# Reordering of the first-phase pipeline: split first activation load, per-tile normalise signals, and rank and slot work moved later on the tensor, vector and GpSimd engines

A Trainium2 kernel in raw Bass, reviewed for correctness before it was run.

## The reference

~~~python
import numpy as np
import jax
import jax.numpy as jnp
def _softmax(x, axis=-1):
    return jax.nn.softmax(x, axis=axis)
def _gelu(x):
    return jax.nn.gelu(x, approximate=True)
def _silu(x):
    return jax.nn.silu(x)
def _sigmoid(x):
    return jax.nn.sigmoid(x)
def _layernorm(x, axis=-1, eps=1e-05):
    m = jnp.mean(x, axis=axis, keepdims=True)
    v = jnp.var(x, axis=axis, keepdims=True)
    return (x - m) / jnp.sqrt(v + eps)
def _scatter_add(tgt, idx, src, axis=0):
    return tgt.at[idx].add(src)
def _segment_sum(src, seg, n):
    return jax.ops.segment_sum(src, seg, n)
kernel_name = 'mk_recurrent_d1_jaxref_r2_c3c93b'
def setup_inputs(seed: int=0):
    np.random.seed(seed)
    _w = jnp.asarray
    def _L0_attn_setup():
        import jax, jax.numpy as jnp
        import numpy as np
        B, S, D, O = (8, 1024, 512, 512)
        key = jax.random.key(seed)
        k_in, k_a, k_bc = jax.random.split(key, 3)
        inputs = jax.random.normal(k_in, (B, S, D), dtype=jnp.float32)
        A = jax.random.uniform(k_a, (D,), minval=-0.99, maxval=0.99, dtype=jnp.float32)
        BC = jax.random.normal(k_bc, (D, O), dtype=jnp.float32) / D
        return {'inputs': inputs, 'A': A, 'BC': BC}
    _L0_attn_in = _L0_attn_setup()
    def _L0_ffn_setup():
        import jax, jax.numpy as jnp
        import numpy as np
        B, S, H, E = (2, 4096, 512, 8)
        SCALE = 0.5
        key = jax.random.key(seed)
        k1, k2 = jax.random.split(key)
        x = jax.random.normal(k1, (B, S, H), dtype=jnp.float32)
        gate_w = jax.random.normal(k2, (E, H), dtype=jnp.float32) * 0.02
        coeff = SCALE * (1.0 + 0.05 * jnp.arange(E, dtype=jnp.float32))
        expert_w = coeff[:, None, None] * jnp.eye(H, dtype=jnp.float32)
        return {'x': x, 'gate_w': gate_w, 'expert_w': expert_w}
    _L0_ffn_in = _L0_ffn_setup()
    _d = {'L0_attn_inputs': _L0_attn_in['inputs'], 'L0_attn_A': _L0_attn_in['A'], 'L0_attn_BC': _L0_attn_in['BC'], 'L0_ffn_gate_w': _L0_ffn_in['gate_w'], 'L0_ffn_expert_w': _L0_ffn_in['expert_w']}
    _x0 = _d['L0_attn_inputs']
    _d['L0_attn_inputs'] = jax.random.normal(jax.random.fold_in(jax.random.key(seed), 1), (4, 2048, 512), dtype=_x0.dtype)
    del _x0
    return _d
def reference(L0_attn_inputs, L0_attn_A, L0_attn_BC, L0_ffn_gate_w, L0_ffn_expert_w):
    def _L0_attn_ref(inputs, A, BC):
        import jax, jax.numpy as jnp
        import numpy as np
        B, S, D, O = (8, 1024, 512, 512)
        x_tfirst = jnp.swapaxes(inputs, 0, 1)
        def step(h, x_t):
            h = h * A + x_t
            return (h, h)
        h0 = jnp.zeros((inputs.shape[0], A.shape[0]), dtype=inputs.dtype)
        _, hs = jax.lax.scan(step, h0, x_tfirst)
        out = jnp.einsum('sbd,do->bso', hs, BC)
        return out
    def _L0_ffn_ref(x, gate_w, expert_w):
        import jax, jax.numpy as jnp
        import numpy as np
        B, S, H, E = (2, 4096, 512, 8)
        SCALE = 0.5
        scores = jnp.einsum('bsh,eh->bse', x, gate_w)
        chosen = jnp.argmax(scores, axis=-1)
        onehot = jax.nn.one_hot(chosen, gate_w.shape[0], dtype=x.dtype)
        expert_out = jnp.einsum('bsh,efh->bsef', x, expert_w)
        return x + jnp.einsum('bsef,bse->bsf', expert_out, onehot)
    x = L0_attn_inputs
    xn = _layernorm(x, axis=-1)
    s = _L0_attn_ref(xn, L0_attn_A, L0_attn_BC)
    g = _silu(_L0_ffn_ref(xn, L0_ffn_gate_w, L0_ffn_expert_w))
    x = x + s * g
    return x
_drawn_inputs = setup_inputs
def setup_inputs(seed=0):
    import zlib
    import numpy as np
    out = dict(_drawn_inputs(seed))
    spreads = {}
    factors = {}
    for name, (base, spread) in spreads.items():
        noise = np.random.default_rng([zlib.crc32(name.encode()), seed]).standard_normal(out[name].shape)
        drawn = base * np.exp(spread * noise) if base else spread * noise
        out[name] = jnp.asarray(drawn.astype(out[name].dtype))
    for name, factor in factors.items():
        out[name] = (out[name] * factor).astype(out[name].dtype)
    return out
~~~

## The kernel before

This version passed the check below.

Parts that the change does not touch are left out, as marked.

~~~python
from contextlib import ExitStack
import numpy as np
import concourse.bass as bass
from concourse import mybir
ALU = mybir.AluOpType
ACT = mybir.ActivationFunctionType
AX = mybir.AxisListType
F32 = mybir.dt.float32
F32R = mybir.dt.float32r
BF16 = mybir.dt.bfloat16
I32 = mybir.dt.int32
P = 128
EPS = 1e-5
def bass_recurrent_routed(nc, x_in, a_in, bc_in, gate_in, expert_in, out):
    BATCH, SEQ, D = x_in.shape
    E = gate_in.shape[0]
    O = bc_in.shape[1]
    TOKENS = BATCH * SEQ
    CH = D // P
    TPG = 2
    GT = TPG * P
    GROUPS = TOKENS // GT
    GPB = SEQ // GT
    BLOCKS = E * CH
    TILES = TOKENS // P + E - 1
    XR = 4
    WR = 2
    RR = 6
    OR = 3
    LOOPS = TILES // RR - 1
    ROW = D + O + 2
    TROWS = E * TOKENS // P + P
    LATE = 2
    LAST = (GROUPS - 1) % 2
    EMPTY = TOKENS
    assert D == O and BLOCKS == GROUPS and CH == 4 and WR == 2 and GPB % 4 == 0 and GROUPS % 4 == 0
    rows = nc.dram_tensor("token_rows", (TOKENS, ROW), F32).ap()
    table = nc.dram_tensor("slot_table", (TROWS, P), I32).ap()
# ... lines 39 to 44 left out
    with ExitStack() as ctx:
        def sb(name, shape, dt):
            return ctx.enter_context(nc.sbuf_tensor(name, shape, dt))
        def sem(name):
            return ctx.enter_context(nc.semaphore(name))
# ... lines 50 to 57 left out
        SIZES = {"x": XR * TPG * D, "hs": 2 * CH * GT, "s": 2 * TPG * (O + 2), "w": WR * D}
# ... lines 59 to 125 left out
        def bank(name, n=1):
            return ctx.enter_context(nc.psum_tensor(name, [P, n, 512], F32))
# ... lines 128 to 132 left out
        score_ps = ps_gate[:, 0, 0:TPG * 2 * E].rearrange("p (t e) -> p t e", t=TPG)
        rank_ps = ps_gate[:, 0, 32:32 + TPG * E].rearrange("p (t e) -> p t e", t=TPG)
        gate_ps = ps_gate[:, 0, 64:64 + CH * E].rearrange("p (c e) -> p c e", c=CH)
        count_ps = ps_gate[:, 0, 96:96 + E]
        slot_ps = ps_gate[:, 0, 128:128 + P]
        part_ps = ps_gate[0:2 * E, 0, 256:256 + GT]
        w_ps = ps_w[:, 0, :]
        x2_ps = [ps_xt[:, v, :] for v in range(2)]
        z_ps = [ps_s[:, v, :] for v in range(2)]
        g_ps = [ps_s[:, 2 + v, :] for v in range(2)]
        x_loaded = [sem(f"x_loaded{v}") for v in range(XR)]
        x_copied = sem("x_copied")
        s_stored = [sem(f"s_stored{v}") for v in range(2)]
        a_loaded = sem("a_loaded")
        bc_loaded = sem("bc_loaded")
        gate_loaded = sem("gate_loaded")
        w_loaded = [sem(f"w_loaded{v}") for v in range(WR)]
        table_empty = sem("table_empty")
        id_stored = [sem(f"id_stored{u}") for u in range(4)]
        blk_loaded = sem("blk_loaded")
        row_loaded = [sem(f"row_loaded{u}") for u in range(RR)]
# ... lines 154 to 167 left out
        shift_ready = sem("shift_ready")
        xn_ready = sem("xn_ready")
        xt_done = sem("xt_done")
        xnt_tail = sem("xnt_tail")
# ... lines 172 to 210 left out
        block = ctx.enter_context(nc.Block())
        def rounds(U, it, c, ring):
            return (U // ring) * it + c // ring
        def wait(engine, semaphore, count):
            if not (isinstance(count, int) and count <= 0):
                engine.wait_ge(semaphore, count)
        @block.sync
        def _(sp):
            def load_x(it, c):
                nc.sync.dma_start(x_sb[:, c % XR], x_g[4 * it + c]).then_inc(x_loaded[c % XR], 16)
            def next_x(it, c):
                sp.wait_ge(xt_done, 4 * it + c + 1)
                load_x(it, c + XR)
            def copy_x(it, c):
                nc.sync.dma_start(rows_g[4 * it + c][:, :, 0:D], x_g[4 * it + c]).then_inc(x_copied, 16)
            def store_s(it, c):
                sp.wait_ge(s_taken, TPG * (4 * it + c + 1))
                sp.wait_ge(mv_taken, 4 * it + c + 1)
                nc.sync.dma_start(rows_g[4 * it + c][:, :, D:ROW], s_out[:, c % 2]).then_inc(s_stored[c % 2], 16)
            def load_w(it, c):
                wait(sp, wt_done, 4 * it + c - WR + 1)
                nc.sync.dma_start(w_stage[:, c % WR], w_e[it + c // CH, c % CH]).then_inc(w_loaded[c % WR], 16)
            load_x(0, 0)
            nc.sync.dma_start(gate_raw, gate_in).then_inc(gate_loaded, 16)
            with nc.allow_non_contiguous_dma(reason="512 decay factors, once"):
                nc.sync.dma_start(a_col[:, :], a_in.rearrange("(c p) -> p c", p=P)).then_inc(a_loaded, 16)
            load_x(0, 1)
            nc.sync.dma_start(bc_raw, bc_in.rearrange("(c p) o -> p c o", p=P)).then_inc(bc_loaded, 16)
            load_x(0, 2)
            for c in range(WR):
                load_w(0, c)
            sp.wait_ge(empty_ready, 1)
            nc.sync.dma_start(table.rearrange("(p r) q -> p (r q)", p=P), empty_ids).then_inc(table_empty, 16)
            sp.wait_ge(table_empty, 16)
            load_x(0, XR - 1)
            with sp.Fori(0, GROUPS // 4 - 1) as it:
                for c in range(4):
                    next_x(it, c)
# ... lines 249 to 259 left out
            for t in range(TPG):
                sp.wait_ge(s_taken, TPG * (GROUPS - 1) + t + 1)
                nc.sync.dma_start(rows_g[GROUPS - 1][:, t, D:ROW], s_out[:, LAST, t]).then_inc(s_stored[LAST], 16)
        @block.gpsimd
        def _(pool):
# ... lines 265 to 272 left out
            nc.gpsimd.iota(prio[:, :, :], [[0, TPG], [-1, E]], base=E, channel_multiplier=0,
                           allow_small_or_imprecise_dtypes=True).then_inc(const_ready, 1)
            nc.gpsimd.iota(e_base[:, :, :], [[0, TPG], [TOKENS // P, E]], base=0, channel_multiplier=0,
                           allow_small_or_imprecise_dtypes=True).then_inc(const_ready, 1)
            nc.gpsimd.iota(j_col[:, :], [[0, 1]], base=0, channel_multiplier=1,
                           allow_small_or_imprecise_dtypes=True).then_inc(const_ready, 1)
            nc.gpsimd.iota(j_row[:, :], [[1, TILES]], base=0, channel_multiplier=0,
                           allow_small_or_imprecise_dtypes=True).then_inc(const_ready, 1)
            nc.gpsimd.iota(token_id[:, :, :], [[GT, 4], [P, TPG]], base=-4 * GT,
                           channel_multiplier=1).then_inc(const_ready, 1)
# ... lines 283 to 288 left out
            def add_identity(it, c):
                w = w_stage[:, c % WR, c % CH]
                pool.wait_ge(w_loaded[c % WR], 16 * (rounds(4, it, c, WR) + 1))
                nc.gpsimd.tensor_tensor(w, w, ident[:, :], ALU.add).then_inc(w_ready, 1)
            def count(it, c):
                pool.wait_ge(onehot_ready, 4 * it + c + 1)
                wait(pool, rank_done, 4 * it + c)
                wait(pool, seen_ready, 4 * it + c)
                nc.gpsimd.tensor_tensor(seen[:, (c + 1) % 2], seen[:, c % 2], onehot[:, c % 2],
                                        ALU.add).then_inc(seen_ready, 1)
            def low_part(it, c):
                pool.wait_ge(hi_done, 4 * it + c + 1)
                wait(pool, s_done, TPG * (4 * it + c - 1))
                nc.gpsimd.tensor_tensor(hs_lo[c % 2], hs[:, c % 2], hs_hi[c % 2],
                                        ALU.subtract).then_inc(lo_done, 1)
            def scatter_ids(it, c):
                u = c % 4
                wait(pool, id_stored[u], 32 * rounds(4, it, c, 4))
                nc.gpsimd.tensor_tensor(token_id[:, u], token_id[:, u], id_step[:, :], ALU.add).then_inc(id_ready, 1)
                pool.wait_ge(table_empty, 16)
                pool.wait_ge(id_ready, 4 * it + c + 1)
                pool.wait_ge(slot_ready, 4 * it + c + 1)
                for t in range(TPG):
                    nc.gpsimd.indirect_dma_start(
                        out=table_flat, out_offset=bass.IndirectOffsetOnAxis(ap=slot_id[:, u, t:t + 1], axis=0),
                        in_=token_id[:, u, t:t + 1], in_offset=None,
                        bounds_check=E * TOKENS - 1, oob_is_err=False).then_inc(id_stored[u], 16)
            add_identity(0, 0)
            pool.wait_ge(bc_hi_done, 1)
            nc.gpsimd.tensor_tensor(bc_lo[:, CH // 2:], bc_raw[:, CH // 2:], bc_hi[:, CH // 2:],
                                    ALU.subtract).then_inc(bc_lo_done, 1)
            low_part(0, 0)
            add_identity(0, 1)
            def group(it, c, left=2):
                count(it, c)
                scatter_ids(it, c)
                if left >= 1:
                    low_part(it, c + 1)
                if left >= 2:
                    add_identity(it, c + 2)
            for c in range(4):
                group(0, c)
            with pool.Fori(1, GROUPS // 4 - 1) as it:
                for c in range(4):
                    group(it, c)
            for c in range(GROUPS - 4, GROUPS):
                group(0, c, left=GROUPS - 1 - c)
            for u in range(4):
                pool.wait_ge(id_stored[u], 32 * (GROUPS // 4))
            pool.wait_ge(blk_row_ready, 1)
            nc.gpsimd.indirect_dma_start(
                out=blk_i, out_offset=None, in_=table,
                in_offset=bass.IndirectOffsetOnAxis(ap=blk_row[:, 0:1], axis=0),
                bounds_check=TROWS - 1, oob_is_err=False).then_inc(blk_loaded, 16)
            def gather(it, c):
                u = c % RR
# ... lines 345 to 347 left out
                pool.wait_ge(x_copied, 16 * GROUPS)
                if isinstance(it, int) and n < RR:
                    pool.wait_ge(slot_tok_ready, 1)
                    tok = slot_tok[:, n:n + 1]
                else:
                    pool.wait_ge(tok_in_ready, n - RR + 1)
                    pool.wait_ge(o_ready, n - RR + 1)
                    tok = tok_in[:, u]
                nc.gpsimd.indirect_dma_start(
                    out=row_sb[:, u], out_offset=None, in_=rows,
                    in_offset=bass.IndirectOffsetOnAxis(ap=tok, axis=0),
                    bounds_check=TOKENS - 1, oob_is_err=False).then_inc(row_loaded[u], 16)
            def scatter(it, c):
                u = c % OR
# ... lines 362 to 367 left out
                nc.gpsimd.indirect_dma_start(
                    out=out_flat, out_offset=bass.IndirectOffsetOnAxis(ap=tok_out[:, u], axis=0),
                    in_=o_sb[:, u], in_offset=None,
                    bounds_check=TOKENS - 1, oob_is_err=False).then_inc(out_stored[u], 16)
            for v in range(2):
                pool.wait_ge(s_stored[v], 16 * (GROUPS // 2 + (TPG - 1 if v == LAST else 0)))
            for c in range(RR):
                gather(0, c)
            with pool.Fori(0, LOOPS) as it:
                for c in range(RR):
                    scatter(it, c)
# ... lines 379 to 386 left out
        def _(act):
            def root(it, c):
                act.wait_ge(var_ready, 4 * it + c + 1)
                wait(act, shift_ready, 4 * it + c)
                nc.scalar.activation(std2[:, :], mv[:, c % 4, :, 1], ACT.Sqrt, bias=eps_col[:, 0:1],
                                     scale=4.0).then_inc(std_ready, 1)
            def normalise(it, c, t):
                if t == 0:
                    act.wait_ge(shift_ready, 4 * it + c + 1)
                xt = x_sb[:, c % XR, t]
                last = nc.scalar.activation(xt, xt, ACT.Identity, bias=shift[:, c % 2, t:t + 1],
                                            scale=mv[:, c % 4, t, 1:2])
                if t == TPG - 1:
                    last.then_inc(xn_ready, 1)
            def copy_tail(it, c):
                act.wait_ge(xt_done, 4 * it + c + 1)
                wait(act, part_done, 4 * it + c)
                nc.scalar.copy(xnt_hi[:, CH // 2:], xt_ps[:, CH // 2:]).then_inc(xnt_tail, 1)
            def copy_head(it, c):
                act.wait_ge(scan_done, CH * (4 * it + c) + CH // 2)
                nc.scalar.copy(xnt_hi[:, :CH // 2], xt_ps[:, :CH // 2]).then_inc(xnt_head, 1)
            def copy_parts(it, c):
                act.wait_ge(part_done, 4 * it + c + 1)
                wait(act, score_done, 4 * it + c)
                nc.scalar.copy(score_sb[:, :], part_ps).then_inc(part_copied, 1)
            def high_part(it, c):
                act.wait_ge(scan_done, CH * (4 * it + c + 1))
# ... lines 414 to 418 left out
            def take_s(it, c):
                v = c % 2
                wait(act, s_stored[v], 16 * rounds(4, it, c, 2))
                nc.scalar.copy(s_out[:, v, :, O:O + 2], mv[:, c % 4]).then_inc(mv_taken, 1)
                for t in range(TPG):
                    act.wait_ge(s_done, TPG * (4 * it + c) + t + 1)
# ... lines 425 to 441 left out
            root(0, 2)
            def group(it, c, left=3, back=True):
                if left >= LATE:
                    block_high(it, c)
# ... lines 446 to 480 left out
            def ids_in(it, c):
                wait(act, row_loaded[c % RR], 16 * rounds(RR, it, c, RR))
                nc.scalar.copy(tok_in[:, c % RR], slot_tok[:, bass.ds(RR * it + c, 1)]).then_inc(tok_in_ready, 1)
            def ids_out(it, c):
                wait(act, out_stored[c % OR], 16 * rounds(RR, it, c, OR))
                nc.scalar.copy(tok_out[:, c % OR], slot_tok[:, bass.ds(RR * it + c, 1)]).then_inc(tok_out_ready, 1)
            def tile(it, c, ahead=True):
                silu(it, c)
                high_x2(it, c + 2)
                ids_out(it, c)
                if ahead:
                    ids_in(it, c + RR)
            act.wait_ge(slot_tok_ready, 1)
            high_x2(0, 0)
            high_x2(0, 1)
            for c in range(RR):
                tile(0, c)
            with act.Fori(1, LOOPS) as it:
                for c in range(RR):
                    tile(it, c)
            for c in range(RR * LOOPS, TILES - 2):
                tile(0, c, ahead=c + RR < TILES)
            for c in range(TILES - 2, TILES):
                silu(0, c)
                ids_out(0, c)
        @block.vector
        def _(dve):
            U = GPB
            def statistics(it, c):
                dve.wait_ge(x_loaded[c % XR], 16 * (rounds(U, it, c, XR) + 1))
                for t in range(TPG):
                    last = nc.vector.bn_stats(stats[:, t, :], x_sb[:, c % XR, t])
                last.then_inc(stats_done, 1)
            def variance(it, c):
                for t in range(TPG):
                    last = nc.vector.bn_aggr(mv[:, c % 4, t], stats[:, t, :])
                last.then_inc(var_ready, 1)
            def scan(it, c):
                n = U * it + c
                v = c % 2
                dve.wait_ge(xt_done, n + 1)
                wait(dve, lo_done, n - 1)
                wait(dve, scan_done, CH * n)
                for k in range(CH):
                    if k == CH // 2:
                        dve.wait_ge(xnt_tail, n + 1)
                    start = 0.0 if c % GPB == 0 else hs[:, 1 - v, k, GT - 1:GT]
                    nc.vector.tensor_tensor_scan(hs[:, v, k, :], a_col[:, k:k + 1].to_broadcast([P, GT]),
                                                 xt_ps[:, k, :], start, ALU.mult, ALU.add).then_inc(scan_done, 1)
            def deviation(it, c, step):
                n = U * it + c
                m = mv[:, c % 4]
                if step == 0:
                    dve.wait_ge(std_ready, n + 1)
                    nc.vector.reciprocal(half[:, :], std2[:, :]).then_inc(dev_step, 1)
                elif step == 1:
                    dve.wait_ge(dev_step, 4 * n + 1)
                    nc.vector.scalar_tensor_tensor(half[:, :], m[:, :, 1], EPS, half[:, :], ALU.add,
                                                   ALU.mult).then_inc(dev_step, 1)
                elif step == 2:
                    dve.wait_ge(dev_step, 4 * n + 2)
                    nc.vector.scalar_tensor_tensor(std[:, :], std2[:, :], 0.25, half[:, :], ALU.mult,
                                                   ALU.add).then_inc(dev_step, 1)
                elif step == 3:
                    dve.wait_ge(dev_step, 4 * n + 3)
                    nc.vector.reciprocal(m[:, :, 1], std[:, :]).then_inc(dev_step, 1)
                else:
                    dve.wait_ge(dev_step, 4 * n + 4)
                    wait(dve, xn_ready, n - 1)
                    nc.vector.scalar_tensor_tensor(shift[:, c % 2], m[:, :, 0], -1.0, m[:, :, 1], ALU.mult,
                                                   ALU.mult).then_inc(shift_ready, 1)
            def low_xnt(it, c):
                n = U * it + c
                dve.wait_ge(xnt_head, n + 1)
                wait(dve, part_done, n)
                nc.vector.tensor_tensor(xnt_lo, xt_ps, xnt_hi, ALU.subtract).then_inc(xnt_lo_done, 1)
            def route(it, c, ahead):
                n = U * it + c
                v = c % 2
                if ahead:
                    deviation(it, c + 2, 0)
                dve.wait_ge(score_done, n + 1)
                nc.vector.tensor_reduce(score[:, :, :], score_ps.rearrange("p t (i e) -> p t e i", e=E), AX.X,
                                        ALU.add).then_inc(gate_step, 1)
                if ahead:
                    deviation(it, c + 2, 1)
                dve.wait_ge(gate_step, 5 * n + 1)
                nc.vector.tensor_reduce(top[:, :], score[:, :, :], AX.X, ALU.max).then_inc(gate_step, 1)
                if ahead:
                    deviation(it, c + 2, 2)
                dve.wait_ge(gate_step, 5 * n + 2)
                for t in range(TPG):
                    last = nc.vector.scalar_tensor_tensor(ranked[:, t], score[:, t], top[:, t:t + 1],
                                                          prio[:, t], ALU.is_equal, ALU.mult)
                last.then_inc(gate_step, 1)
                if ahead:
                    deviation(it, c + 2, 3)
                dve.wait_ge(gate_step, 5 * n + 3)
                nc.vector.tensor_reduce(first[:, :], ranked[:, :, :], AX.X, ALU.max).then_inc(gate_step, 1)
                if ahead:
                    deviation(it, c + 2, 4)
                dve.wait_ge(gate_step, 5 * n + 4)
                wait(dve, rank_done, n - 1)
                wait(dve, seen_ready, n - 1)
                for t in range(TPG):
                    last = nc.vector.tensor_scalar(onehot[:, v, t], ranked[:, t], first[:, t:t + 1], None,
                                                   ALU.is_equal)
                last.then_inc(onehot_ready, 1)
            def place(it, c):
                n = U * it + c
                u = c % 4
                dve.wait_ge(rank_done, n + 1)
                nc.vector.tensor_tensor(placed[:, :, :], rank_ps, onehot[:, c % 2], ALU.mult).then_inc(gate_step, 1)
                dve.wait_ge(gate_step, 5 * n + 5)
                wait(dve, id_stored[u], 32 * rounds(U, it, c, 4))
                with nc.allow_low_precision(reason="one whole number below 2**24 and zeros: the sum is exact"):
                    nc.vector.tensor_reduce(slot_id[:, u], placed[:, :, :], AX.X, ALU.add).then_inc(slot_ready, 1)
            def block_low(it, c):
                n = U * it + c
                dve.wait_ge(w_hi_done, n + 1)
                nc.vector.tensor_tensor(w_lo[:, n], w_ps, w_hi[:, n], ALU.subtract).then_inc(w_lo_done, 1)
            for c in range(2):
                statistics(0, c)
                dve.wait_ge(stats_done, c + 1)
                variance(0, c)
                for step in range(5):
                    deviation(0, c, step)
                if c == 0:
                    dve.wait_ge(gate_hi_done, 1)
                    nc.vector.tensor_tensor(gate_hl[:, :, E:2 * E], gate_ps, gate_hl[:, :, 0:E],
                                            ALU.subtract).then_inc(gate_ready, 1)
            dve.wait_ge(const_ready, 14)
            dve.wait_ge(a_loaded, 16)
            scan(0, 0)
            low_xnt(0, 0)
            dve.wait_ge(bc_hi_done, 1)
            nc.vector.tensor_tensor(bc_lo[:, :CH // 2], bc_raw[:, :CH // 2], bc_hi[:, :CH // 2],
                                    ALU.subtract).then_inc(bc_lo_done, 1)
            statistics(0, 2)
            dve.wait_ge(stats_done, 3)
            variance(0, 2)
            route(0, 0, True)
            def group(it, c, left=3):
                if left >= 1:
                    scan(it, c + 1)
                    low_xnt(it, c + 1)
                place(it, c)
                if left >= LATE:
                    block_low(it, c)
                if left >= 3:
                    statistics(it, c + 3)
                    dve.wait_ge(stats_done, U * it + c + 4)
                    wait(dve, mv_taken, U * it + c)
                    dve.sem_inc(mv_free, 1)
                    variance(it, c + 3)
                if left >= 1:
                    route(it, c + 1, left >= 3)
            for c in range(GPB):
                group(0, c)
            with dve.Fori(1, BATCH - 1) as b:
                for c in range(GPB):
                    group(b, c)
            for c in range(GROUPS - GPB, GROUPS):
                group(0, c, left=GROUPS - 1 - c)
            def step(ins, k):
                ins.then_inc(plan_step, 1)
                dve.wait_ge(plan_step, k)
            dve.wait_ge(count_done, 1)
            step(nc.vector.tensor_scalar(tile_i[:, 0], count_ps, float(P - 1), None, ALU.add), 1)
            step(nc.vector.tensor_scalar(tile_i[:, 1], tile_i[:, 0], P.bit_length() - 1, None,
                                         ALU.logical_shift_right), 2)
            step(nc.vector.tensor_copy(tile_f[:, :], tile_i[:, 1]), 3)
            step(nc.vector.tensor_tensor_scan(tile_cum[:, :], ones_f[:, :], tile_f[:, :], 0.0, ALU.mult, ALU.add), 4)
            step(nc.vector.tensor_scalar(done[:, :], tile_cum[:, :], j_col[:, 0:1], None, ALU.is_le), 5)
            nc.vector.tensor_reduce(pick[:, 0:1], done[:, :], AX.X, ALU.add)
            step(nc.vector.tensor_tensor(done_n[:, :], done[:, :], tile_f[:, :], ALU.mult), 6)
            step(nc.vector.tensor_reduce(pick[:, 1:2], done_n[:, :], AX.X, ALU.add), 7)
            step(nc.vector.tensor_scalar(pick[:, 2:3], pick[:, 0:1], float(TOKENS // P), j_col[:, 0:1],
                                         ALU.mult, ALU.add), 8)
# ... lines 660 to 672 left out
            def normalise(it, c):
                row = row_sb[:, c % RR]
                dve.wait_ge(row_loaded[c % RR], 16 * (rounds(RR, it, c, RR) + 1))
                wait(dve, x2_done, RR * it + c - 1)
                nc.vector.tensor_scalar(xn2[:, c % 2], row[:, 0:D], row[:, D + O:D + O + 1], row[:, D + O + 1:ROW],
                                        ALU.subtract, ALU.mult).then_inc(xn2_ready, 1)
            def low_x2(it, c):
                dve.wait_ge(x2_hi_done, RR * it + c + 1)
                nc.vector.tensor_tensor(x2_lo[c % 2], x2_ps[c % 2], x2_hi[c % 2],
                                        ALU.subtract).then_inc(x2_lo_done, 1)
            def product(it, c):
                dve.wait_ge(silu_done, RR * it + c + 1)
                wait(dve, out_stored[c % OR], 16 * rounds(RR, it, c, OR))
                nc.vector.tensor_tensor(o_sb[:, c % OR], row_sb[:, c % RR, D:D + O], g_ps[c % 2],
                                        ALU.mult).then_inc(prod_done, 1)
            def residual(it, c):
                dve.wait_ge(prod_done, RR * it + c + 1)
                nc.vector.tensor_tensor(o_sb[:, c % OR], o_sb[:, c % OR], row_sb[:, c % RR, 0:D],
                                        ALU.add).then_inc(o_ready, 1)
            def tile(it, c, ahead=3):
                if ahead >= 3:
                    normalise(it, c + 3)
                if ahead >= 2:
                    low_x2(it, c + 2)
                product(it, c)
# ... lines 698 to 703 left out
            for c in range(RR):
                tile(0, c)
            with dve.Fori(1, LOOPS) as it:
                for c in range(RR):
                    tile(it, c)
            for c in range(RR * LOOPS, TILES):
                tile(0, c, ahead=TILES - 1 - c)
        @block.tensor
        def _(pe):
            pe.wait_ge(const_ready, 14)
            def turn_x(it, c):
                pe.wait_ge(xn_ready, 4 * it + c + 1)
                wait(pe, scan_done, CH * (4 * it + c))
                wait(pe, xnt_lo_done, 4 * it + c)
                for t in range(TPG):
                    for k in range(CH):
                        last = nc.tensor.transpose(xt_ps[:, k, t * P:(t + 1) * P],
                                                   x_sb[:, c % XR, t, k * P:(k + 1) * P], ident[:, :])
                last.then_inc(xt_done, 1)
            def score_parts(it, c):
                pe.wait_ge(xnt_lo_done, 4 * it + c + 1)
                wait(pe, slot_ready, 4 * it + c)
                for k in range(CH):
                    nc.tensor.matmul(part_ps, gate_hl[:, k], xnt_hi[:, k], start=(k == 0), stop=False)
                    last = nc.tensor.matmul(part_ps, gate_hl[:, k], xnt_lo[:, k], start=False, stop=(k == CH - 1))
                last.then_inc(part_done, 1)
            def scores(it, c):
                for t in range(TPG):
                    last = nc.tensor.transpose(score_ps[:, t], score_sb[:, t * P:(t + 1) * P],
                                               ident[0:2 * E, 0:2 * E])
                last.then_inc(score_done, 1)
            def ranks(it, c):
                pe.wait_ge(onehot_ready, 4 * it + c + 1)
                wait(pe, seen_ready, 4 * it + c)
                wait(pe, slot_ready, 4 * it + c)
                nc.tensor.matmul(rank_ps, ones[:, :], e_base[:, :, :], start=True, stop=False)
                for i in range(TPG):
                    nc.tensor.matmul(rank_ps, ones[:, :], seen[:, c % 2, i].unsqueeze(1).to_broadcast([P, TPG, E]),
                                     start=False, stop=False)
                for t in range(1, TPG):
                    for i in range(t):
                        nc.tensor.matmul(rank_ps[:, t], ones[:, :], onehot[:, c % 2, i], start=False, stop=False)
                last = nc.tensor.matmul(rank_ps, before[:, :], onehot[:, c % 2], start=False, stop=True)
                last.then_inc(rank_done, 1)
            def turn_w(it, c):
                pe.wait_ge(w_ready, 4 * it + c + 1)
                wait(pe, w_lo_done, 4 * it + c)
                for f in range(CH):
                    last = nc.tensor.transpose(w_ps[:, f * P:(f + 1) * P], w_stage[:, c % WR, f],
                                               ident[:, :])
                last.then_inc(wt_done, 1)
            def product_hi(it, c, t):
                v = c % 2
                if t == 0:
                    pe.wait_ge(hi_done, 4 * it + c + 1)
                    wait(pe, s_taken, TPG * (4 * it + c - 1))
                for k in range(CH):
                    left = hs_hi[v][:, k, t * P:(t + 1) * P]
                    nc.tensor.matmul(ps_s[:, 2 * v + t], left, bc_hi[:, k], start=(k == 0), stop=False)
                    nc.tensor.matmul(ps_s[:, 2 * v + t], left, bc_lo[:, k], start=False, stop=False)
            def product_lo(it, c, t, before_scores=False):
                v = c % 2
                pe.wait_ge(lo_done, 4 * it + c + 1)
                for k in range(CH):
                    if before_scores and k == CH - 1:
                        pe.wait_ge(part_copied, 4 * it + c + 2)
                    last = nc.tensor.matmul(ps_s[:, 2 * v + t], hs_lo[v][:, k, t * P:(t + 1) * P], bc_hi[:, k],
                                            start=False, stop=(k == CH - 1))
                last.then_inc(s_done, 1)
            def keep_warm(times):
                for _ in range(times):
                    nc.tensor.transpose(ps_s[:, 3, 0:P], ident[:, :], ident[:, :])
            pe.wait_ge(gate_loaded, 16)
            for k in range(CH):
                last = nc.tensor.transpose(gate_ps[:, k], gate_raw[:, k * P:(k + 1) * P], ident[0:E, 0:E])
            last.then_inc(gate_turned, 1)
            keep_warm(17)
            turn_x(0, 0)
            keep_warm(8)
            pe.wait_ge(gate_ready, 1)
            turn_w(0, 0)
            keep_warm(14)
            score_parts(0, 0)
            turn_x(0, 1)
            pe.wait_ge(part_copied, 1)
            scores(0, 0)
            pe.wait_ge(bc_lo_done, 2)
            def group(it, c, turned=False, weights=True):
                if not turned:
                    turn_x(it, c + 1)
                product_hi(it, c, 0)
                ranks(it, c)
                product_hi(it, c, 1)
                score_parts(it, c + 1)
                product_lo(it, c, 0, before_scores=True)
                scores(it, c + 1)
                product_lo(it, c, 1)
                if weights:
                    turn_w(it, c + 1)
            for c in range(4):
                group(0, c, turned=(c == 0))
            with pe.Fori(1, GROUPS // 4 - 1) as it:
                for c in range(4):
                    group(it, c)
            for c in range(GROUPS - 4, GROUPS - 1):
                group(0, c, weights=c + 1 < GROUPS - LATE)
            ranks(0, GROUPS - 1)
            product_hi(0, GROUPS - 1, 0)
            pe.wait_ge(seen_ready, GROUPS)
            pe.wait_ge(slot_ready, GROUPS)
            for i in range(TPG):
                last = nc.tensor.matmul(count_ps, ones[:, :], seen[:, GROUPS % 2, i], start=(i == 0),
                                        stop=(i == TPG - 1))
            last.then_inc(count_done, 1)
            product_lo(0, GROUPS - 1, 0)
            product_hi(0, GROUPS - 1, 1)
            product_lo(0, GROUPS - 1, 1)
            for c in range(GROUPS - LATE, GROUPS):
                turn_w(0, c)
            pe.wait_ge(blk_f_ready, 1)
            nc.tensor.transpose(slot_ps, blk_f, ident[:, :]).then_inc(slot_turned, 1)
            pe.wait_ge(s_taken, TPG * GROUPS)
            keep_warm(40)
            def turn_x2(it, c):
                v = c % 2
                pe.wait_ge(xn2_ready, RR * it + c + 1)
                wait(pe, x2_lo_done, RR * it + c - 1)
                for k in range(CH):
                    last = nc.tensor.transpose(x2_ps[v][:, k * P:(k + 1) * P], xn2[:, v, k * P:(k + 1) * P],
                                               ident[:, :])
                last.then_inc(x2_done, 1)
            def expert(it, c, e):
                v = c % 2
                pe.wait_ge(x2_lo_done, RR * it + c + 1)
                wait(pe, silu_done, RR * it + c - 1)
                for k in range(CH):
# ... lines 840 to 843 left out
                    last = nc.tensor.matmul(z_ps[v], lo, wh, start=False, stop=(k == CH - 1))
                last.then_inc(z_done, 1)
            def tile(it, c, ahead=True):
                e = nc.tensor.value_load(e_row[0:1, bass.ds(RR * it + c, 1)], min_val=0, max_val=E - 1)
                if ahead:
# ... lines 849 to 860 left out
_INS = ["L0_attn_inputs", "L0_attn_A", "L0_attn_BC", "L0_ffn_gate_w", "L0_ffn_expert_w"]
def kernel(**inputs):
# ... lines 863 to 868 left out
    for name in _INS:
        a = _np.ascontiguousarray(inputs[name])
        arrays[f"in_{name}_dram"] = a
        args.append(nc.dram_tensor(f"in_{name}_dram", a.shape, _mybir.dt.from_np(a.dtype), kind="ExternalInput").ap())
    shape = inputs["L0_attn_inputs"].shape
    out = nc.dram_tensor("out_0_dram", shape, _mybir.dt.float32, kind="ExternalOutput").ap()
# ... lines 875 to 878 left out
~~~

## The change

The change shortens start-up and takes waits off the critical path of the scan and routing phase. The first group's activations arrive as two DMAs so that statistics can begin on the first tile, and `xn_ready` counts tiles, so transposes of a tile start as soon as it is normalised. On the tensor engine `ranks` moves behind `score_parts` and the first `product_lo`. The vector engine runs the two `place` steps inside the next group's `route`, and GpSimd runs `low_part` before `scatter_ids`. A few more warm-up transposes are issued at the start.

~~~diff
--- before.py
+++ after.py
@@ -140,8 +140,9 @@
         x2_ps = [ps_xt[:, v, :] for v in range(2)]
         z_ps = [ps_s[:, v, :] for v in range(2)]
         g_ps = [ps_s[:, 2 + v, :] for v in range(2)]
         x_loaded = [sem(f"x_loaded{v}") for v in range(XR)]
+        x_first = sem("x_first")
         x_copied = sem("x_copied")
         s_stored = [sem(f"s_stored{v}") for v in range(2)]
         a_loaded = sem("a_loaded")
         bc_loaded = sem("bc_loaded")
@@ -229,9 +230,10 @@
                 nc.sync.dma_start(rows_g[4 * it + c][:, :, D:ROW], s_out[:, c % 2]).then_inc(s_stored[c % 2], 16)
             def load_w(it, c):
                 wait(sp, wt_done, 4 * it + c - WR + 1)
                 nc.sync.dma_start(w_stage[:, c % WR], w_e[it + c // CH, c % CH]).then_inc(w_loaded[c % WR], 16)
-            load_x(0, 0)
+            nc.sync.dma_start(x_sb[:, 0, 0], x_g[0][:, 0]).then_inc(x_first, 16)
+            nc.sync.dma_start(x_sb[:, 0, 1:], x_g[0][:, 1:]).then_inc(x_loaded[0], 16)
             nc.sync.dma_start(gate_raw, gate_in).then_inc(gate_loaded, 16)
             with nc.allow_non_contiguous_dma(reason="512 decay factors, once"):
                 nc.sync.dma_start(a_col[:, :], a_in.rearrange("(c p) -> p c", p=P)).then_inc(a_loaded, 16)
             load_x(0, 1)
@@ -320,11 +322,11 @@
             low_part(0, 0)
             add_identity(0, 1)
             def group(it, c, left=2):
                 count(it, c)
-                scatter_ids(it, c)
                 if left >= 1:
                     low_part(it, c + 1)
+                scatter_ids(it, c)
                 if left >= 2:
                     add_identity(it, c + 2)
             for c in range(4):
                 group(0, c)
@@ -393,12 +395,10 @@
             def normalise(it, c, t):
                 if t == 0:
                     act.wait_ge(shift_ready, 4 * it + c + 1)
                 xt = x_sb[:, c % XR, t]
-                last = nc.scalar.activation(xt, xt, ACT.Identity, bias=shift[:, c % 2, t:t + 1],
-                                            scale=mv[:, c % 4, t, 1:2])
-                if t == TPG - 1:
-                    last.then_inc(xn_ready, 1)
+                nc.scalar.activation(xt, xt, ACT.Identity, bias=shift[:, c % 2, t:t + 1],
+                                     scale=mv[:, c % 4, t, 1:2]).then_inc(xn_ready, 1)
             def copy_tail(it, c):
                 act.wait_ge(xt_done, 4 * it + c + 1)
                 wait(act, part_done, 4 * it + c)
                 nc.scalar.copy(xnt_hi[:, CH // 2:], xt_ps[:, CH // 2:]).then_inc(xnt_tail, 1)
@@ -505,11 +505,16 @@
                 ids_out(0, c)
         @block.vector
         def _(dve):
             U = GPB
-            def statistics(it, c):
-                dve.wait_ge(x_loaded[c % XR], 16 * (rounds(U, it, c, XR) + 1))
+            def statistics(it, c, start=False):
+                if start:
+                    dve.wait_ge(x_first, 16)
+                else:
+                    dve.wait_ge(x_loaded[c % XR], 16 * (rounds(U, it, c, XR) + 1))
                 for t in range(TPG):
+                    if start and t == 1:
+                        dve.wait_ge(x_loaded[0], 16)
                     last = nc.vector.bn_stats(stats[:, t, :], x_sb[:, c % XR, t])
                 last.then_inc(stats_done, 1)
             def variance(it, c):
                 for t in range(TPG):
@@ -545,24 +550,39 @@
                     dve.wait_ge(dev_step, 4 * n + 3)
                     nc.vector.reciprocal(m[:, :, 1], std[:, :]).then_inc(dev_step, 1)
                 else:
                     dve.wait_ge(dev_step, 4 * n + 4)
-                    wait(dve, xn_ready, n - 1)
+                    wait(dve, xn_ready, TPG * (n - 1))
                     nc.vector.scalar_tensor_tensor(shift[:, c % 2], m[:, :, 0], -1.0, m[:, :, 1], ALU.mult,
                                                    ALU.mult).then_inc(shift_ready, 1)
             def low_xnt(it, c):
                 n = U * it + c
                 dve.wait_ge(xnt_head, n + 1)
                 wait(dve, part_done, n)
                 nc.vector.tensor_tensor(xnt_lo, xt_ps, xnt_hi, ALU.subtract).then_inc(xnt_lo_done, 1)
-            def route(it, c, ahead):
+            def place(it, c, step):
+                n = U * it + c
+                u = c % 4
+                if step == 0:
+                    dve.wait_ge(rank_done, n + 1)
+                    nc.vector.tensor_tensor(placed[:, :, :], rank_ps, onehot[:, c % 2], ALU.mult).then_inc(gate_step, 1)
+                else:
+                    dve.wait_ge(gate_step, 5 * n + 5)
+                    wait(dve, id_stored[u], 32 * rounds(U, it, c, 4))
+                    with nc.allow_low_precision(reason="one whole number below 2**24 and zeros: the sum is exact"):
+                        nc.vector.tensor_reduce(slot_id[:, u], placed[:, :, :], AX.X, ALU.add).then_inc(slot_ready, 1)
+            def route(it, c, ahead, behind=True):
                 n = U * it + c
                 v = c % 2
                 if ahead:
                     deviation(it, c + 2, 0)
                 dve.wait_ge(score_done, n + 1)
+                if behind:
+                    place(it, c - 1, 0)
                 nc.vector.tensor_reduce(score[:, :, :], score_ps.rearrange("p t (i e) -> p t e i", e=E), AX.X,
                                         ALU.add).then_inc(gate_step, 1)
+                if behind:
+                    place(it, c - 1, 1)
                 if ahead:
                     deviation(it, c + 2, 1)
                 dve.wait_ge(gate_step, 5 * n + 1)
                 nc.vector.tensor_reduce(top[:, :], score[:, :, :], AX.X, ALU.max).then_inc(gate_step, 1)
@@ -585,23 +605,14 @@
                 for t in range(TPG):
                     last = nc.vector.tensor_scalar(onehot[:, v, t], ranked[:, t], first[:, t:t + 1], None,
                                                    ALU.is_equal)
                 last.then_inc(onehot_ready, 1)
-            def place(it, c):
-                n = U * it + c
-                u = c % 4
-                dve.wait_ge(rank_done, n + 1)
-                nc.vector.tensor_tensor(placed[:, :, :], rank_ps, onehot[:, c % 2], ALU.mult).then_inc(gate_step, 1)
-                dve.wait_ge(gate_step, 5 * n + 5)
-                wait(dve, id_stored[u], 32 * rounds(U, it, c, 4))
-                with nc.allow_low_precision(reason="one whole number below 2**24 and zeros: the sum is exact"):
-                    nc.vector.tensor_reduce(slot_id[:, u], placed[:, :, :], AX.X, ALU.add).then_inc(slot_ready, 1)
             def block_low(it, c):
                 n = U * it + c
                 dve.wait_ge(w_hi_done, n + 1)
                 nc.vector.tensor_tensor(w_lo[:, n], w_ps, w_hi[:, n], ALU.subtract).then_inc(w_lo_done, 1)
             for c in range(2):
-                statistics(0, c)
+                statistics(0, c, start=(c == 0))
                 dve.wait_ge(stats_done, c + 1)
                 variance(0, c)
                 for step in range(5):
                     deviation(0, c, step)
@@ -618,14 +629,16 @@
                                     ALU.subtract).then_inc(bc_lo_done, 1)
             statistics(0, 2)
             dve.wait_ge(stats_done, 3)
             variance(0, 2)
-            route(0, 0, True)
+            route(0, 0, True, behind=False)
             def group(it, c, left=3):
                 if left >= 1:
                     scan(it, c + 1)
                     low_xnt(it, c + 1)
-                place(it, c)
+                if left == 0:
+                    place(it, c, 0)
+                    place(it, c, 1)
                 if left >= LATE:
                     block_low(it, c)
                 if left >= 3:
                     statistics(it, c + 3)
@@ -711,19 +724,20 @@
         @block.tensor
         def _(pe):
             pe.wait_ge(const_ready, 14)
             def turn_x(it, c):
-                pe.wait_ge(xn_ready, 4 * it + c + 1)
                 wait(pe, scan_done, CH * (4 * it + c))
                 wait(pe, xnt_lo_done, 4 * it + c)
                 for t in range(TPG):
+                    pe.wait_ge(xn_ready, TPG * (4 * it + c) + t + 1)
                     for k in range(CH):
                         last = nc.tensor.transpose(xt_ps[:, k, t * P:(t + 1) * P],
                                                    x_sb[:, c % XR, t, k * P:(k + 1) * P], ident[:, :])
                 last.then_inc(xt_done, 1)
             def score_parts(it, c):
                 pe.wait_ge(xnt_lo_done, 4 * it + c + 1)
-                wait(pe, slot_ready, 4 * it + c)
+                wait(pe, slot_ready, 4 * it + c - 1)
+                wait(pe, onehot_ready, 4 * it + c)
                 for k in range(CH):
                     nc.tensor.matmul(part_ps, gate_hl[:, k], xnt_hi[:, k], start=(k == 0), stop=False)
                     last = nc.tensor.matmul(part_ps, gate_hl[:, k], xnt_lo[:, k], start=False, stop=(k == CH - 1))
                 last.then_inc(part_done, 1)
@@ -731,12 +745,14 @@
                 for t in range(TPG):
                     last = nc.tensor.transpose(score_ps[:, t], score_sb[:, t * P:(t + 1) * P],
                                                ident[0:2 * E, 0:2 * E])
                 last.then_inc(score_done, 1)
-            def ranks(it, c):
+            def ranks(it, c, more=True):
                 pe.wait_ge(onehot_ready, 4 * it + c + 1)
                 wait(pe, seen_ready, 4 * it + c)
                 wait(pe, slot_ready, 4 * it + c)
+                if more:
+                    pe.wait_ge(part_copied, 4 * it + c + 2)
                 nc.tensor.matmul(rank_ps, ones[:, :], e_base[:, :, :], start=True, stop=False)
                 for i in range(TPG):
                     nc.tensor.matmul(rank_ps, ones[:, :], seen[:, c % 2, i].unsqueeze(1).to_broadcast([P, TPG, E]),
                                      start=False, stop=False)
@@ -760,20 +776,19 @@
                 for k in range(CH):
                     left = hs_hi[v][:, k, t * P:(t + 1) * P]
                     nc.tensor.matmul(ps_s[:, 2 * v + t], left, bc_hi[:, k], start=(k == 0), stop=False)
                     nc.tensor.matmul(ps_s[:, 2 * v + t], left, bc_lo[:, k], start=False, stop=False)
-            def product_lo(it, c, t, before_scores=False):
+            def product_lo(it, c, t):
                 v = c % 2
                 pe.wait_ge(lo_done, 4 * it + c + 1)
                 for k in range(CH):
-                    if before_scores and k == CH - 1:
-                        pe.wait_ge(part_copied, 4 * it + c + 2)
                     last = nc.tensor.matmul(ps_s[:, 2 * v + t], hs_lo[v][:, k, t * P:(t + 1) * P], bc_hi[:, k],
                                             start=False, stop=(k == CH - 1))
                 last.then_inc(s_done, 1)
             def keep_warm(times):
                 for _ in range(times):
                     nc.tensor.transpose(ps_s[:, 3, 0:P], ident[:, :], ident[:, :])
+            keep_warm(4)
             pe.wait_ge(gate_loaded, 16)
             for k in range(CH):
                 last = nc.tensor.transpose(gate_ps[:, k], gate_raw[:, k * P:(k + 1) * P], ident[0:E, 0:E])
             last.then_inc(gate_turned, 1)
@@ -791,12 +806,12 @@
             def group(it, c, turned=False, weights=True):
                 if not turned:
                     turn_x(it, c + 1)
                 product_hi(it, c, 0)
-                ranks(it, c)
                 product_hi(it, c, 1)
                 score_parts(it, c + 1)
-                product_lo(it, c, 0, before_scores=True)
+                product_lo(it, c, 0)
+                ranks(it, c)
                 scores(it, c + 1)
                 product_lo(it, c, 1)
                 if weights:
                     turn_w(it, c + 1)
@@ -806,9 +821,9 @@
                 for c in range(4):
                     group(it, c)
             for c in range(GROUPS - 4, GROUPS - 1):
                 group(0, c, weights=c + 1 < GROUPS - LATE)
-            ranks(0, GROUPS - 1)
+            ranks(0, GROUPS - 1, more=False)
             product_hi(0, GROUPS - 1, 0)
             pe.wait_ge(seen_ready, GROUPS)
             pe.wait_ge(slot_ready, GROUPS)
             for i in range(TPG):
~~~

## The check

The check is the build for the chip, then a run in the instruction-level simulator with its race detector on. The run must end, and the outputs must be finite and agree with the reference within bounds. The ways it can end:

A. it passes
B. a data race: two accesses to the same memory (SBUF, PSUM or DRAM) that nothing orders, a PSUM bank conflict among them
C. a semaphore race: a wait that different increments can meet, or an increment or clear that is not ordered with a wait and can change what the wait sees
D. deadlock or hang: instructions wait on each other for ever, whether the build finds the cycle, the simulator stops, or the run times out
E. NaN or inf turns up in an output or on the way
F. wrong values: finite, but they differ from the reference by more than the check allows
G. a read of memory that was never written or still holds another tile's data, or an access out of bounds
H. the build refuses the kernel: no space, an operand or instruction that the hardware rules do not allow, or a check of the builder such as low-precision accumulation
I. the chip stops the program with an error

## The review, before the run

Numbers: 32 groups, two tiles per group, four x slots. Groups are written c, and counts are 1-based.

**The shared bank `ps_gate` (largest risk).** `part_ps`, `rank_ps`, `score_ps` and `count_ps` share one bank. PE writes it, ACT reads `part_ps`, and DVE reads `rank_ps` and `score_ps`. The PE order is now `score_parts(c+1)`, `product_lo(c,0)`, `ranks(c)`, `scores(c+1)`.
- `score_parts(c+1)` waits `slot_ready` ≥ c, so `place(c-1)` has read `rank_ps`. It also waits `onehot_ready` ≥ c+1, so the score reduce of c is finished. The added `wait(pe, onehot_ready, 4 * it + c)` is present.
- `ranks(c)` waits `part_copied` ≥ c+2, so ACT has left the bank. That wait also covers the `score_sb` read in `scores(c+1)`.
- DVE reads `rank_ps` only after `dve.wait_ge(score_done, n + 1)`, when `scores(c+1)` has finished writing. The next PE write is `score_parts(c+2)`, held by `slot_ready` ≥ c+1 and `onehot_ready` ≥ c+2.
- For the last group `more=False` is right: `ranks(30)` already waited for 32 copies. `count_ps` waits for `slot_ready` 32.
- The rank and part accumulation groups stay contiguous on PE, so neither start flag cuts the other. `scores` runs before `rank_ps` is read, but a start clears bits and not data. The packed transposes in `xt_ps` already rely on that.

**`gate_step`.** There are five increments per group. In `route(n)`, the `placed` write brings the count to 5n and the score reduce brings it to 5n+1. `place(n-1,1)` waits for 5(n-1)+5 = 5n, and the next wait is 5n+1. All increments come from DVE in order. `route(0,0)` skips place, and group 31 does both steps under `left == 0`. Each group is placed once, 0 to 31, including c = 7 of each batch trip.

**`onehot` and `seen`.** `place(c,0)` reads `onehot[:, c % 2]` while `route(c+1)` writes the other half. Its read after write is covered through `rank_done`. `count(c+1)` waits `rank_done` ≥ c+1 before overwriting the half of `seen` that `ranks(c)` reads.

**`xn_ready`.** There are now two increments per group. `turn_x` waits 2n+t+1. `deviation` waits `TPG * (n - 1)`, which means groups through n-2 are normalised before that half of `shift` is reused. PE reads tile 0 while ACT writes tile 1, and these are disjoint bytes. An unshown waiter on `xn_ready` would break this; none appears in the visible engine code.

**Split load.** `x_first` gets one DMA. `x_loaded[0]` still gets 16 per round, so the later `16 * (rounds + 1)` waits hold. `statistics(0,0)` waits on both before the matching `bn_stats`. ACT follows through `shift_ready`, and the refill of slot 0 follows through `xt_done`. Both slices have matching shapes.

**Deadlock, the place deserving least trust.** `slot_ready` c+1 now comes from `route(c+1)`, which needs `score_done` c+2 and `std_ready` c+4.
- PE reaches `scores(c+1)` needing `slot_ready` c only, `lo_done` c+1 and `part_copied` c+2.
- `low_part(c)` runs in Pool group c-1, before `scatter_ids(c-1)`, so it does not wait on the new slot. `low_part(c+1)` needs `hi_done` c+2 and `s_done` 2c, neither of which needs slot c.
- `turn_w(c+1)` needs `add_identity(c+1)`, behind `scatter_ids(c-1)`, which needs `slot_ready` c. DVE provides that one group earlier.
- `block_low(c)` precedes `route(c+1)` and needs ACT's `block_high(c)`, which needs the `turn_w(c)` of PE group c-1.
- At the tail, `ranks(31)` needs `slot_ready` 31, `place(31)` needs `rank_done` 32, and `count(31)` needs `rank_done` 31.

Every edge goes to an earlier step. The unseen ACT order matters less, because `s_done` no longer waits for `part_copied`.

**Other.** `id_stored` counts and the `slot_id` ring are unchanged. `product_hi(c,1)` has its waits from t = 0, and its bank is separate. `keep_warm(4)` runs after `const_ready` and writes bank 3 of `ps_s` before any other use. The arithmetic is unchanged, and the low-precision context moved with its reduce.

Chances: A 88%, B 4%, C 1%, D 4%, E 0.5%, F 1%, G 0.5%, H 0.5%, I 0.5%.

Forecast: A

## The result

The version passed the check.

## Why

The run shows that the version passes. No run here leaves out a single guard, so every slip below is a reading of the code and is not run. Groups are numbered 0 to 31, and semaphore values are totals.

**One PSUM bank, three engines.** `part_ps`, `rank_ps`, `score_ps` and `count_ps` are slices of `ps_gate[:, 0, ...]`. PE now runs `score_parts(c+1)`, `product_lo(c, 0)`, `ranks(c)`, `scores(c+1)`.
- ACT's read of `part_ps` ends before PE writes the bank again, because `ranks` holds `pe.wait_ge(part_copied, 4 * it + c + 2)`. This wait replaces the one removed from `product_lo`. It also guards `score_sb`, since `scores` has no wait of its own. Dropping it would leave PE unordered with ACT on both.
- DVE reads `rank_ps` and `score_ps` after `dve.wait_ge(score_done, n + 1)`, when PE's writes of that round are over.
- PE's next write to the bank is `score_parts(c+2)`. It needs `slot_ready` at c+1, so `place(c)` has read `rank_ps`, and `onehot_ready` at c+2, so `route(c+1)` has read `score_ps`. At the end there is no such step: `ranks(31)` waits for `onehot_ready` 32 and `slot_ready` 31, `place(31, 0)` reads `rank_ps` after `rank_done` 32, and `count_ps` is written after `slot_ready` 32.
- The transposes in `scores` touch the bank before `rank_ps` is read. The Trainium skill's page "PSUM — Partial Sum Buffer" says that a start clears status bits and not data.

**The loosened slot wait.** In PE order `score_parts(c+1)` stands before `scores(c+1)`. In DVE order the wait for `score_done` c+2 stands before `place(c, 0)` and `place(c, 1)`, inside `route(c+1)`. `place(c, 1)` raises `slot_ready` to c+1. With the old `wait(pe, slot_ready, 4 * it + c)`, `score_parts(c+1)` would ask for c+1. PE would wait for DVE's slot while DVE waited for PE's scores. The new count asks for c. The old wait also implied that the scores had been read, and `wait(pe, onehot_ready, 4 * it + c)` implies that too.

**The end of the ring.** `part_copied` reaches 32. In `ranks(31)` the moved wait would ask for 33 and never be met, so `more=False` is needed there. Group 31 has no following `route`, and `if left == 0` runs both of its `place` steps.

**`gate_step`.** Before `route(n)`, for n of at least 1, the count is 4n + (n−1) = 5n−1. The write of `placed` makes it 5n, and the score reduce makes it 5n+1. `place(n-1, 1)` waits for 5(n−1)+5 = 5n, and the next wait is 5n+1. All increments come from DVE, in its program order. Putting the score reduce first would let it meet the 5n wait that stands for `placed`.

**`xn_ready`.** It now rises twice per group. `turn_x` waits for 2n+t+1, and `deviation` waits for `TPG * (n - 1)`, which means groups through n−2 are normalised. A plain n−1 would no longer have stood for both tiles of group n−2, the last readers of `shift[:, c % 2]`; whether ACT's own order would still have protected them depends on lines left out.

**Split load.** The first tile has its own `x_first`, and the rest adds 16 to `x_loaded[0]`. The later count `16 * (rounds(U, it, c, XR) + 1)` therefore still names one load per round. Two increments of 16 on `x_loaded[0]` would have met later waits one load early.

**GpSimd.** `low_part(c+1)` needs `hi_done` c+2 and `s_done` 2c, and neither needs the slot of group c. It can stand before `scatter_ids(c)`.

The evidence does not settle which of these guards the simulator would have caught if absent. The order of ACT's calls inside its group is partly left out. That the ACT edges close no cycle rests on the run having ended.

## On a chip

As read above, semaphores order the accesses between engines that the change touches, but no run above was on a chip and no timing is shown. Whether the added `keep_warm(4)` helps is also open: the Trainium skill's page "TensorE: Matmul & The Clock Gate" says that transposes do not count as PE activity in the way matmuls do.

## The review in hindsight

The forecast was right. The deciding step was to write down the new PE order and check every access to the shared bank against it: "`score_parts(c+1)` waits `slot_ready` ≥ c, so `place(c-1)` has read `rank_ps`. It also waits `onehot_ready` ≥ c+1". That closed both the bank conflict and the most likely cycle. The counts for `gate_step`, `xn_ready` and the last group were worked out with numbers and agree with the code.

One real gap is in the deadlock trace. It says that PE reaches `scores(c+1)` "needing `slot_ready` c only, `lo_done` c+1 and `part_copied` c+2". `ranks(c)` stands before `scores(c+1)` and also waits for `onehot_ready` c+1 and `seen_ready` c. Both close. `route(c)` raises the first, and it stands before `route(c+1)` on DVE. `count(c-1)` raises the second; it is the first step of Pool group c−1 and needs `rank_done` c−1, which an earlier PE group gives.

The review rightly kept some doubt for waiters on `xn_ready` in lines left out. Its reason for giving the unseen ACT order less weight, that "`s_done` no longer waits for `part_copied`", holds for tile 0 alone: `product_lo(c, 1)` stands behind `ranks(c)` and so behind its wait for `part_copied` c+2.

## What to carry to other kernels

When a step moves behind another engine's next step, recompute every wait that stood for its completion: the old count may now ask for something that only later code on the waiting engine makes possible. List what the old wait implied besides its name, such as another slice of the same PSUM bank having been read, and find the line that now guarantees it. When a semaphore starts to count finer units, rescale every waiter, and check the first and last rounds, where a look-ahead count can exceed the total. When a DMA is split in two and the first part is awaited alone, give that part its own semaphore: the Trainium skill's page "DMA: Bandwidth & Descriptors" says that two DMAs in flight on one semaphore can fill each other's count, so a partial count does not say which bytes have landed. If both parts share a semaphore, wait for the sum of both and recompute the later counts.
